# A change to a kernel

A Trainium2 kernel in raw Bass. Each change is traced through the code before it is run; then its result is given, and at the end why.

## The inputs

From the reference program:

~~~python
kernel_name = 'mk_adaln_d1_jaxref_r8_70c74a'
_drawn_inputs = setup_inputs
def setup_inputs(seed: int=0):
    np.random.seed(seed)
    _w = jnp.asarray
    def _L0_attn_setup():
        import math
        import jax, jax.numpy as jnp
        import numpy as np
        HEADS = 16
        key = jax.random.key(seed)
        k1, k2, k3, k4, k5 = jax.random.split(key, 5)
        B, S, D = (2, 256, 128)
        return {'x': jax.random.normal(k1, (B, S, D), dtype=jnp.float32), 'Wqkv': jax.random.normal(k2, (3 * D, D), dtype=jnp.float32) * (1.0 / math.sqrt(D)), 'bqkv': jax.random.normal(k3, (3 * D,), dtype=jnp.float32) * 0.02, 'Wo': jax.random.normal(k4, (D, D), dtype=jnp.float32) * (1.0 / math.sqrt(D)), 'bo': jax.random.normal(k5, (D,), dtype=jnp.float32) * 0.02}
    _L0_attn_in = _L0_attn_setup()
    def _L0_ffn_setup():
        import jax, jax.numpy as jnp
        import numpy as np
        K_TOP = 2
        key = jax.random.key(seed)
        k1, k2, k3 = jax.random.split(key, 3)
        B, S, H, E = (4, 256, 128, 8)
        hidden_states = jax.random.normal(k1, (B, S, H), dtype=jnp.float32)
        router_w = jax.random.normal(k2, (E, H), dtype=jnp.float32) * 0.02
        expert_weights = jax.random.normal(k3, (E, H, H), dtype=jnp.float32) * 0.02
        return {'hidden_states': hidden_states, 'router_w': router_w, 'expert_weights': expert_weights}
    _L0_ffn_in = _L0_ffn_setup()
    _L0_c = _w((lambda *s: np.random.randn(*s).astype(np.float32) * 0.05)(4, 128))
    _L0_wmod = _w((lambda *s: np.random.randn(*s).astype(np.float32) * 0.05)(128, 6 * 128) * 128 ** (-0.5))
    _d = {'L0_attn_x': _L0_attn_in['x'], 'L0_attn_Wqkv': _L0_attn_in['Wqkv'], 'L0_attn_bqkv': _L0_attn_in['bqkv'], 'L0_attn_Wo': _L0_attn_in['Wo'], 'L0_attn_bo': _L0_attn_in['bo'], 'L0_ffn_router_w': _L0_ffn_in['router_w'], 'L0_ffn_expert_weights': _L0_ffn_in['expert_weights'], 'L0_c': _L0_c, 'L0_wmod': _L0_wmod}
    _x0 = _d['L0_attn_x']
    _d['L0_attn_x'] = jax.random.normal(jax.random.fold_in(jax.random.key(seed), 1), (4, 1024, 128), dtype=_x0.dtype)
    del _x0
    return _d
def setup_inputs(seed=0):
    import zlib
    import numpy as np
    out = dict(_drawn_inputs(seed))
    spreads = {}
    factors = {'L0_attn_bqkv': 26.499, 'L0_attn_bo': 8.0}
    for name, (base, spread) in spreads.items():
        noise = np.random.default_rng([zlib.crc32(name.encode()), seed]).standard_normal(out[name].shape)
        drawn = base * np.exp(spread * noise) if base else spread * noise
        out[name] = jnp.asarray(drawn.astype(out[name].dtype))
    for name, factor in factors.items():
        out[name] = (out[name] * factor).astype(out[name].dtype)
    return out
~~~

## The kernel

This version passes the check below. Parts that the changes do not touch are left out, as marked.

~~~python
from contextlib import ExitStack
import concourse.bass as bass
from concourse import mybir
ALU = mybir.AluOpType
ACT = mybir.ActivationFunctionType
AX = mybir.AxisListType
F32 = mybir.dt.float32
F32R = mybir.dt.float32r
U32 = mybir.dt.uint32
I32 = mybir.dt.int32
P = 128
HEADS = 16
# ... lines 13 to 19 left out
SHIFT_ROW = 32
STACK_ROWS = 34
SETUP_CT, SETUP_SILU, SETUP_WQKV, SETUP_MOD, SETUP_COLUMNS, SETUP_ALL = 1, 4, 5, 6, 10, 11
def reached(eng, sem, count):
    if not isinstance(count, int) or count > 0:
        eng.wait_ge(sem, count)
def reached_apart(eng, sem, count, past, past_count):
    if not isinstance(count, int):
        count = eng.to_reg(count)
        eng.wait_ge(past, past_count)
    reached(eng, sem, count)
def spread(ap, axis, n):
    ap = ap.unsqueeze(axis)
    shape = list(ap.shape)
    shape[axis] = n
    return ap.broadcast_to(shape)
def adaln_block(nc, x, Wqkv, bqkv, Wo, bo, router_w, expert_w, c, wmod, out):
    B, S, D = x.shape
    hd = D // HEADS
    J = HEADS
    R = S // HEADS
    G = P // R
    T = B * S // P
    TB = S // P
    NE = router_w.shape[0]
    TOK = R * J
    KT = TOK // P
    HALF = TOK // 2
    JH = J // 2
    SCALE = float(hd) ** -0.5
    assert D == P and hd == 8 and G == 2 and HALF == 512 and T % 2 == 0
# ... lines 51 to 56 stand in the diff
            return ctx.enter_context(nc.sbuf_tensor(name, shape, dt))
        def sem(name):
            return ctx.enter_context(nc.semaphore(name))
        x_all = sb("x_all", [P, T, D])
        out_all = sb("out_all", [P, T, D])
        ident = sb("ident", [P, P])
        wqkv_in = sb("wqkv_in", [P, 3, D])
        wo_in = sb("wo_in", [P, D])
        router_in = sb("router_in", [NE, D])
# ... lines 66 to 68 left out
        bqkv_rows = sb("bqkv_rows", [P, 3 * D])
        bo_rows = sb("bo_rows", [P, D])
# ... lines 71 to 78 stand in the diff
        c_exp1 = sb("c_exp1", [P, B])
        c_sig = sb("c_sig", [P, B])
        siluT = sb("siluT", [P, B])
        mod_tab = sb("mod_tab", [P, T, 4])
        gate_flag = sb("gate_flag", [P, 2 * B])
        gate_sign = sb("gate_sign", [P, 2 * B])
# ... lines 85 to 101 stand in the diff
        rstd1 = sb("rstd1", [P, 1])
        xhat = sb("xhat", [P, D])
# ... lines 104 to 115 stand in the diff
        bounds = sb("bounds", [P, 2])
        half = sb("half", [P, 2])
# ... lines 118 to 122 left out
        key_stack = sb("key_stack", [P, 2, G, J, R], F32R)
# ... lines 124 to 126 left out
        max_neg = sb("max_neg", [P, G * KT])
        max_hi = sb("max_hi", [P, G * KT], F32R)
# ... lines 129 to 137 stand in the diff
        moments2 = sb("moments2", [P, 2])
        var_eps2 = sb("var_eps2", [P, 1])
        rstd2 = sb("rstd2", [P, 1])
        x1hat = sb("x1hat", [P, D])
        h2T = sb("h2T", [P, P])
# ... lines 143 to 165 left out
        ps_scores = ctx.enter_context(nc.psum_tensor("ps_scores", [P, G, TOK], F32))
# ... lines 167 to 181 stand in the diff
            qkT_done qk_hi_done qk_parts_done values_done
# ... lines 183 to 189 stand in the diff
            coef0_done coef1_done coef_done
            base_done mix4_done mix2_done mixed_done out_done
        """.split()
        ev = {n: sem(n) for n in names}
        scores_ready = [[sem(f"scores_ready_{k}_{g}") for g in range(G)] for k in range(KT)]
        probs_ready = [[sem(f"probs_ready_{k}_{g}") for g in range(G)] for k in range(KT)]
        pv_done = [sem(f"pv_done_{k}") for k in range(KT)]
        experts_done = [sem(f"experts_done_{k}") for k in range(2)]
        weighted_done = [sem(f"weighted_done_{k}") for k in range(2)]
# ... lines 199 to 212 stand in the diff
        def times(eng, t, n):
            return t * n if isinstance(t, int) else eng.to_reg(t * n)
# ... lines 215 to 218 left out
        def _(sp):
# ... lines 220 to 224 left out
            for h in range(2):
                sp.dma_start(bqk_cols[h * R:(h + 1) * R, 0:1], bias_parts[0, h], allow_slow_non_contiguous=True).then_inc(bias_cols_loaded, 16)
# ... lines 227 to 232 stand in the diff
                reached(sp, k_loaded, loaded_before)
# ... lines 234 to 240 left out
            def read_stacks(u1, parity, scores_before):
# ... lines 242 to 253 left out
                for h in range(2):
                    rows = q_scr[h].rearrange("a (d i) c -> (a d) (i c)", d=hd)
                    for rep in range(2):
                        p0 = h * 64 + rep * 16
                        sp.dma_start(queries[p0:p0 + 16, parity].rearrange("p i g r -> p (i g r)"),
# ... lines 259 to 270 stand in the diff
                dst = out_tiles[w] if isinstance(w, int) else out_tiles[bass.ds(w, 1)]
                if isinstance(w, int):
                    sp.dma_start(dst, src).then_inc(out_stored, 16)
# ... lines 274 to 288 stand in the diff
        def _(pool):
            g = nc.gpsimd
            g.memset(ident[:], 0.0).then_inc(ident0, 1)
# ... lines 292 to 294 left out
            for e in range(NE):
# ... lines 296 to 302 stand in the diff
            pool.wait_ge(pool_consts, 1)
            for n in range(G):
                g.memset(head_far[n * R:(n + 1) * R, n:n + 1], 0.0).then_inc(pool_consts, 1)
                pool.wait_ge(pool_consts, 2 + n)
            def rstd(u1, stats, var_eps, out_, done_in, done_var, done_out):
                reached_apart(pool, ev[done_in], u1, x_rest, 16)
                g.tensor_scalar(var_eps[:], stats[:, 1:2], EPS, 1.0, ALU.add, ALU.mult).then_inc(ev[done_var], 1)
                reached(pool, ev[done_var], u1)
                g.tensor_tensor(out_[:], var_eps[:], minus_half[:], ALU.pow).then_inc(ev[done_out], 1)
            def squares_of_tile(u1):
                reached(pool, ev["qkT_done"], u1)
                flat, src = squares[:].rearrange("p c t -> p (c t)"), qkT[:].rearrange("p c t -> p (c t)")
                g.tensor_tensor(flat, src, src, ALU.mult).then_inc(ev["squares_done"], 1)
            def bounds_of_tile(u1, parity):
# ... lines 317 to 328 left out
                g.tensor_scalar(minus_if[:], span[:], SPAN_MAX, -1.0 / SCALE, ALU.is_le, ALU.mult).then_inc(ev["bounded_done"], 1)
# ... lines 330 to 339 stand in the diff
                    p0 = 64 * h + SHIFT_ROW
                    rows = slice(p0, p0 + 2)
                    g.tensor_scalar(query_stack[rows, parity].rearrange("p i g r -> p (i g r)"),
                                    ones_col[rows, :].broadcast_to([2, JH * G * R]), shift[rows, :], row_mask[rows, :],
                                    ALU.mult, ALU.mult).then_inc(ev["shift_rows_done"], 1)
                reached_apart(pool, ev["shift_rows_done"], rows_count, x_rest, 16)
            rstd(1, moments1, var_eps1, rstd1, "moments1_done", "var1_done", "rstd1_done")
# ... lines 347 to 358 stand in the diff
                pool.wait_ge(setup_dve, SETUP_ALL)
# ... lines 360 to 369 left out
                g.tensor_tensor(dst, src, bias, ALU.add).then_inc(ev["x_gated_done"], 1)
            def mix(w, w1):
# ... lines 372 to 380 left out
                if isinstance(w, int):
                    g.tensor_tensor(out_all[:, w, :], base[:], mixed[:], ALU.add).then_inc(ev["out_done"], 1)
                else:
# ... lines 384 to 407 stand in the diff
                mix(T - 1, T)
            tiles(pool, tile, last)
        @block.scalar
# ... lines 411 to 416 stand in the diff
            def tile(t, parity, before, after):
                t1 = plus(act, t, 1)
                for k in range(KT):
                    for g in range(G):
                        reached(act, scores_ready[k][g], t1)
# ... lines 422 to 430 stand in the diff
                for _ in range(n):
# ... lines 432 to 450 left out
            def setup_columns():
                pe.wait_ge(setup_dve, SETUP_MOD)
                for chunk in range(2, 6):
# ... lines 454 to 463 stand in the diff
                                          gate_cols[:, n:n + 1].broadcast_to([P, P]), ident[:], start=True, stop=True)
                mm.then_inc(setup_pe, 1)
            def a_transpose(u1):
                reached(pe, ev["xhat_done"], u1)
                nc.tensor.transpose(ps_a[:, 0:P], xhat[:], ident[:]).then_inc(ev["xhatT_done"], 1)
            def a_project(u1):
# ... lines 470 to 478 left out
            def a_norms(u1):
                reached(pe, ev["squares_done"], u1)
                for n in range(2):
                    mm = nc.tensor.matmul(ps_a[:, n * J:(n + 1) * J], squares[:, n, :], head_sum[:, n, :], start=True, stop=True)
                mm.then_inc(ev["norms_done"], 1)
            def a_normT(u1):
                reached(pe, ev["norm_max_done"], u1)
# ... lines 486 to 492 stand in the diff
                reached(pe, k_loaded, loaded)
# ... lines 494 to 534 left out
            def weigh(t, t1, parity, k):
# ... lines 536 to 538 left out
                for g in range(G):
                    reached(pe, probs_ready[k][g], t1)
                    for h in range(2):
                        q = 32 * (2 * g + h)
                        mm = nc.tensor.matmul(ps_attn[q:q + 32, :], values[:, parity, g, k, :],
# ... lines 544 to 572 stand in the diff
                nc.tensor.matmul(ps_c[:, 1, 0:NE], h2T[:], routerT[:], start=True, stop=True).then_inc(ev["logits_done"], 1)
            def c_experts(w, w1, pair):
# ... lines 575 to 580 stand in the diff
                e0, n = pair * NE // 4, (pair % 2) * 2 * D
# ... lines 582 to 585 left out
                mm = nc.tensor.matmul(ps_c[:, pair // 2, n:n + 2 * D], h2T[:], rhs, start=True, stop=True)
                if pair % 2:
                    mm.then_inc(experts_done[pair // 2], 1)
# ... lines 589 to 595 stand in the diff
                        m_stage(t1, 1 - parity, t1)
                    for g in range(G):
                        if k < KT - 1:
                            scores(t1, parity, k + 1, g, t1)
# ... lines 600 to 648 stand in the diff
                for pair in range(4):
                    c_experts(w, T, pair)
            setup_first()
# ... lines 652 to 658 stand in the diff
            a_norm_spread(1)
# ... lines 660 to 662 left out
            a_transpose(2)
# ... lines 664 to 676 stand in the diff
            v = nc.vector
            def step(ins):
                step.n += 1
                ins.then_inc(setup_dve, 1)
                dve.wait_ge(setup_dve, step.n)
# ... lines 682 to 689 stand in the diff
                reached_apart(dve, ev["stats1_done"], u1, x_rest, 16)
                v.bn_aggr(moments1[:], stats1[:]).then_inc(ev["moments1_done"], 1)
# ... lines 692 to 696 left out
                v.tensor_scalar(dst, src, moments1[:, 0:1], rstd1[:], ALU.subtract, ALU.mult).then_inc(ev["xhat_done"], 1)
            def mod_col(u, k):
                return mod_tab[:, u, k:k + 1] if isinstance(u, int) else \
                    mod_tab[:, bass.ds(u, 1), k:k + 1].rearrange("p a k -> p (a k)")
# ... lines 701 to 728 left out
            def a_norm_top(u1):
                reached(dve, ev["normT_done"], u1)
                v.tensor_reduce(norm_top[:], ps_a[0:2 + G, 0:P], AX.X, ALU.max).then_inc(ev["norm_top_done"], 1)
                reached(dve, ev["norm_top_done"], u1)
                v.tensor_scalar(norm_diag[:], norm_mix[:], norm_top[:], None, ALU.mult).then_inc(ev["norm_diag_done"], 1)
# ... lines 734 to 740 stand in the diff
            def m_stage(u, parity, is_bounded):
                with dve.If(is_bounded == 0):
# ... lines 743 to 753 left out
                    for h in range(2):
                        rows = slice(64 * h + SHIFT_ROW, 64 * h + SHIFT_ROW + 2)
                        v.tensor_copy(query_stack[rows, parity].rearrange("p i g r -> p g i r"),
                                      ps_scores[rows, :, 0:HALF].rearrange("p g (i r) -> p g i r", r=R)).then_inc(m_taken, 1)
# ... lines 758 to 780 stand in the diff
                v.bn_aggr(moments2[:], stats2[:]).then_inc(ev["moments2_done"], 1)
            def c_x1hat(w1):
                reached(dve, ev["rstd2_done"], w1)
                reached(dve, ev["moments2_done"], w1)
                v.tensor_scalar(x1hat[:], x1[:], moments2[:, 0:1], rstd2[:], ALU.subtract, ALU.mult)\
# ... lines 786 to 792 stand in the diff
                v.max(top_logits[:], ps_c[:, 1, 0:NE]).then_inc(ev["top_logits_done"], 1)
                reached(dve, ev["top_logits_done"], w1)
                v.tensor_scalar(logits0[:], ps_c[:, 1, 0:NE], top_logits[:, 0:1], None, ALU.subtract)\
                    .then_inc(ev["logits0_done"], 1)
            def c_router_top(w1):
# ... lines 798 to 827 left out
            def c_base(w, w1):
                b = batch_of(dve, w)
                reached(dve, ev["bias_w_done"], w1)
                reached(dve, ev["out_done"], w)
                gate = gates[:, b, :] if isinstance(b, int) else gates[:, bass.ds(b, 1), :].rearrange("p a d -> p (a d)")
                v.scalar_tensor_tensor(out=base[:], in0=gate, scalar=bias_w[:], in1=x1[:], op0=ALU.mult,
                                       op1=ALU.add).then_inc(ev["base_done"], 1)
            def c_weigh(w1, n):
                reached(dve, experts_done[n], w1)
                reached(dve, ev["coef_done"], w1)
                v.tensor_tensor(weighted[:, 4 * n:4 * n + 4, :], ps_c[:, n, :].rearrange("p (e d) -> p e d", d=D),
                                spread(coef[:, 4 * n:4 * n + 4], 2, D), ALU.mult).then_inc(weighted_done[n], 1)
# ... lines 840 to 847 stand in the diff
            def tile(t, parity, before, after):
                u, u1, w = plus(dve, t, 1), plus(dve, t, 2), plus(dve, t, -1)
# ... lines 850 to 905 stand in the diff
                c_logits(T)
# ... lines 907 to 917 left out
            dve.wait_ge(setup_pe, 1)
# ... lines 919 to 932 stand in the diff
            step(v.tensor_tensor(siluT[:], cT[:], c_sig[:], ALU.mult))
# ... lines 934 to 955 left out
            for odd in range(2):
                ins = v.tensor_copy(bv[odd * R:(odd + 1) * R], bq[odd * R:(odd + 1) * R, odd, :, 2, :])
# ... lines 958 to 971 stand in the diff
            step(v.tensor_tensor(gate_size[:].rearrange("p (k b) -> p k b", k=2), gate_ps,
                                 gate_sign[:].rearrange("p (k b) -> p k b", k=2), ALU.mult))
            step(v.scalar_tensor_tensor(out=gate_cols[:], in0=gate_size[:], scalar=GATE_MIN, in1=gate_sign[:],
# ... lines 975 to 985 stand in the diff
_OUTS = [((4, 1024, 128), "float32")]
# ... lines 987 to 1004 left out
~~~

## The check

Each version is built for the chip and then run in the instruction-level simulator with its race detector on. The run must end, and the outputs must be finite and agree with the reference within bounds. A version can fail by a data race, a semaphore race, a deadlock, NaN or inf, wrong values, a read of memory that it has not written, or a refusal by the build. The simulator fills memory that was never written with NaN and refuses most reads of bytes that still belong to an earlier tile.

## Change 1, to the kernel above

~~~diff
--- before.py
+++ after.py
@@ -51,6 +51,7 @@
     x_tiles = x.rearrange("b s d -> (b s) d").rearrange("(t p) d -> p t d", p=P)
     out_tiles = out.rearrange("b s d -> (b s) d").rearrange("(t p) d -> t p d", p=P)
     k_scr = nc.dram_tensor("k_scr", [G, 2, P, R], F32, kind="Internal").ap()
+    a_scr = nc.dram_tensor("a_scr", [J, hd + 1, G, R], F32, kind="Internal").ap()
     q_scr = nc.dram_tensor("q_scr", [2, 3, P // 2, P], F32, kind="Internal").ap()
     with ExitStack() as ctx:
         def sb(name, shape, dt=F32):
@@ -71,8 +72,7 @@
         wqkT = sb("wqkT", [P, 2, D])
         wvT = sb("wvT", [P, 2, KT, hd])
         bqk_cols = sb("bqk_cols", [P, 2])
-        wo_perm = sb("wo_perm", [P, 2, R])
-        woT = sb("woT", [R, 2, D])
+        woT = sb("woT", [P, D])
         routerT = sb("routerT", [P, NE])
         cT = sb("cT", [P, B])
         c_exp = sb("c_exp", [P, B])
@@ -85,17 +85,18 @@
         gate_size = sb("gate_size", [P, 2 * B])
         gate_cols = sb("gate_cols", [P, 2 * B])
         gates = sb("gates", [P, B, D])
-        wo_gated = sb("wo_gated", [R, 2, B, D])
+        wo_gated = sb("wo_gated", [P, B, D])
         bo_gated = sb("bo_gated", [P, B, D])
         experts_gated = sb("experts_gated", [P, B, NE, D])
         bv = sb("bv", [P, KT, hd])
         expert_ids = sb("expert_ids", [P, NE])
         minus_half = sb("minus_half", [P, 1])
-        ones_rows = sb("ones_rows", [2 + G, P])
+        ones_rows = sb("ones_rows", [2 + G, P], F32R)
         ones_col = sb("ones_col", [P, 1])
         row_mask = sb("row_mask", [P, 1])
-        head_sum = sb("head_sum", [P, 2, J])
-        norm_mix = sb("norm_mix", [2 + G, 3])
+        head_rows = sb("head_rows", [P, 2, J])
+        head_sum = sb("head_sum", [P, 2, J], F32R)
+        norm_mix = sb("norm_mix", [2 + G, 4])
         stats1 = sb("stats1", [P, 6])
         moments1 = sb("moments1", [P, 2])
         var_eps1 = sb("var_eps1", [P, 1])
@@ -104,12 +105,12 @@
         hT = sb("hT", [P, P])
         qkT = sb("qkT", [P, 2, P])
         qk_parts = sb("qk_parts", [P, 2, 2, P], F32R)
-        squares = sb("squares", [P, 2, P])
+        squares = sb("squares", [P, 2, P], F32R)
         key_min = sb("key_min", [P, 1])
         head_far = sb("head_far", [P, G])
         norm_max = sb("norm_max", [P, 2 + G])
         norm_top = sb("norm_top", [2 + G, 1])
-        norm_diag = sb("norm_diag", [2 + G, 3])
+        norm_diag = sb("norm_diag", [2 + G, 4], F32R)
         norm_all = sb("norm_all", [P, 3])
         products = sb("products", [P, 2])
         bounds_cut = sb("bounds_cut", [P, 2])
@@ -129,9 +130,10 @@
         max_parts = sb("max_parts", [P, G * KT, 2])
         probs = sb("probs", [P, 2, G, TOK])
         attn = sb("attn", [P, 8, R])
-        sums_inv = sb("sums_inv", [P, 4, 4])
-        vals = sb("vals", [P, G, R])
-        valsT = sb("valsT", [R, 2, P])
+        attnT = sb("attnT", [P, P])
+        sums = sb("sums", [P, P])
+        sums_inv = sb("sums_inv", [P, P])
+        valsT = sb("valsT", [P, P])
         x_gated = sb("x_gated", [P, D])
         x1 = sb("x1", [P, D])
         stats2 = sb("stats2", [P, 6])
@@ -167,15 +169,16 @@
         ps_attn = ctx.enter_context(nc.psum_tensor("ps_attn", [P, 512], F32))
         ps_a = ctx.enter_context(nc.psum_tensor("ps_a", [P, 512], F32))
         ps_c = ctx.enter_context(nc.psum_tensor("ps_c", [P, 2, 512], F32))
-        x_first, x_rest, c_loaded, wmod_loaded, w_loaded, bqkv_loaded, small_loaded, experts_loaded = (
-            sem("x_first"), sem("x_rest"), sem("c_loaded"), sem("wmod_loaded"), sem("w_loaded"), sem("bqkv_loaded"),
+        x_first, x_early, x_rest, c_loaded, wmod_loaded, w_loaded, bqkv_loaded, small_loaded, experts_loaded = (
+            sem("x_first"), sem("x_early"), sem("x_rest"), sem("c_loaded"), sem("wmod_loaded"), sem("w_loaded"), sem("bqkv_loaded"),
             sem("small_loaded"), sem("experts_loaded"))
         bias_cols_loaded = sem("bias_cols_loaded")
         out_stored = sem("out_stored")
         k_written, q_written, k_loaded, q_loaded = sem("k_written"), sem("q_written"), sem("k_loaded"), sem("q_loaded")
+        a_written, a_loaded = sem("a_written"), sem("a_loaded")
         ident0, ident_ready, pool_consts = sem("ident0"), sem("ident_ready"), sem("pool_consts")
         dve_consts = sem("dve_consts")
-        setup_dve, setup_pe, setup_act, bv_ready, wo_permuted = sem("setup_dve"), sem("setup_pe"), sem("setup_act"), sem("bv_ready"), sem("wo_permuted")
+        setup_dve, setup_pe, setup_act, bv_ready, stack_ones = sem("setup_dve"), sem("setup_pe"), sem("setup_act"), sem("bv_ready"), sem("stack_ones")
         experts_are_gated = sem("experts_are_gated")
         names = """
             stats1_done moments1_done var1_done rstd1_done xhat_done xhatT_done hT_done qkv_ps_done
@@ -183,7 +186,7 @@
             squares_done norms_done key_min_done norm_max_done normT_done norm_top_done norm_diag_done norm_spread_done
             norm_all_done products_done bounds_cut_done bounds_done span_done sigma_done bounded_done
             shift_done shift_rows_done
-            attn_saved attnT_done sums_inv_done vals_done valsT_ps_done valsT_done attn_proj_done x_gated_done x1_done
+            attn_saved sums_inv_done valsT_done attn_proj_done x_gated_done x1_done
             stats2_done moments2_done var2_done rstd2_done x1hat_done x1hatT_done h2T_done logits_done
             top_logits_done logits0_done router_exp_done router_inv_done router_p_done top_p_done top_id_done
             top_idf_done pair_sum_done pair_eps_done pair_inv_done pair_w_done pair_pw_done bias_w_done
@@ -199,14 +202,14 @@
         M_PE, M_DVE = G * KT + 1, G * KT + 3 + 2
         m_scores, m_taken = sem("m_scores"), sem("m_taken")
         def tiles(eng, tile, last):
-            tile(0, 0, before=0, after=2)
-            tile(1, 1, before=1, after=2)
-            with eng.Fori(2, T - 2, 2) as i:
-                even = nc.s_assert_within(i, 2, T - 4, skip_runtime_bounds_check_because="i goes up by twos from 2")
-                tile(even, 0, before=2, after=2)
-                tile(even + 1, 1, before=2, after=2)
-            tile(T - 2, 0, before=2, after=1)
-            tile(T - 1, 1, before=2, after=0)
+            for t in range(4):
+                tile(t, t % 2, before=t, after=2)
+            with eng.Fori(4, T - 2, 2) as i:
+                even = nc.s_assert_within(i, 4, T - 4, skip_runtime_bounds_check_because="i goes up by twos from 4")
+                tile(even, 0, before=3, after=2)
+                tile(even + 1, 1, before=3, after=2)
+            tile(T - 2, 0, before=3, after=1)
+            tile(T - 1, 1, before=3, after=0)
             last()
         def plus(eng, t, n):
             return t + n if isinstance(t, int) else eng.snap(t + n)
@@ -227,6 +230,10 @@
             sp.dma_start(bqk_cols[:, 1:2], bqkv.rearrange("(j c d o) -> c d j o", c=3, d=hd, o=1)[1],
                          allow_slow_non_contiguous=True).then_inc(bias_cols_loaded, 16)
             sp.dma_start(bqkv_rows[:], bqkv.partition_broadcast(P)).then_inc(bqkv_loaded, 16)
+            sp.dma_start(x_all[:, 1:4, :], x_tiles[:, 1:4, :]).then_inc(x_early, 16)
+            sp.dma_start(wo_in[:], Wo).then_inc(small_loaded, 16)
+            sp.dma_start(router_in[:], router_w).then_inc(small_loaded, 16)
+            sp.dma_start(bo_rows[:], bo.partition_broadcast(P)).then_inc(small_loaded, 16)
             def write_parts(u1):
                 loaded_before = times(sp, plus(sp, u1, -1), 64)
                 reached(sp, ev["qk_parts_done"], u1)
@@ -259,12 +266,25 @@
                                      rows[8 * rep:8 * rep + 16]).then_inc(q_loaded, 16)
             write_parts(1)
             read_stacks(1, 0, None)
-            sp.dma_start(x_all[:, 1:T, :], x_tiles[:, 1:T, :]).then_inc(x_rest, 16)
-            sp.dma_start(wo_in[:], Wo).then_inc(small_loaded, 16)
-            sp.dma_start(router_in[:], router_w).then_inc(small_loaded, 16)
-            sp.dma_start(bo_rows[:], bo.partition_broadcast(P)).then_inc(small_loaded, 16)
+            write_parts(2)
+            sp.dma_start(x_all[:, 4:T, :], x_tiles[:, 4:T, :]).then_inc(x_rest, 16)
             sp.dma_start(experts_in[:], expert_w.rearrange("e h o -> h e o")).then_inc(experts_loaded, 16)
-            write_parts(2)
+            def write_attn(w1):
+                loaded_before = times(sp, plus(sp, w1, -1), 32)
+                reached(sp, ev["attn_saved"], w1)
+                reached(sp, a_loaded, loaded_before)
+                for g in range(G):
+                    for h in range(2):
+                        q = 32 * (2 * g + h)
+                        sp.dma_start(a_scr[8 * h:8 * h + 8, :, g, :].rearrange("j m r -> m j r"), attn[q:q + hd + 1]).then_inc(a_written, 16)
+            def read_attn(w1):
+                vals_before = plus(sp, w1, -1)
+                written = times(sp, w1, 64)
+                reached(sp, a_written, written)
+                reached(sp, ev["valsT_done"], vals_before)
+                rows = a_scr.rearrange("j m g r -> j m (g r)")
+                sp.dma_start(sums[:], rows[:, hd:hd + 1].broadcast_to([J, hd, P])).then_inc(a_loaded, 16)
+                sp.dma_start(attnT[:], rows[:, 0:hd]).then_inc(a_loaded, 16)
             def store(w):
                 reached(sp, ev["out_done"], plus(sp, w, 1))
                 src = out_all[:, w, :] if isinstance(w, int) else out_all[:, bass.ds(w, 1), :]
@@ -274,15 +294,21 @@
                 else:
                     sp.dma_start(dst.rearrange("t p d -> p t d"), src).then_inc(out_stored, 16)
             def tile(t, parity, before, after):
+                if before:
+                    write_attn(t)
                 if after:
                     read_stacks(plus(sp, t, 2), 1 - parity, t)
-                if (after == 2):
+                if before:
+                    read_attn(t)
+                if before == 3:
+                    store(plus(sp, t, -3))
+                if after == 2:
                     write_parts(plus(sp, t, 3))
-                if before == 2:
-                    store(plus(sp, t, -2))
             def last():
-                store(T - 2)
-                store(T - 1)
+                write_attn(T)
+                read_attn(T)
+                for w in range(T - 3, T):
+                    store(w)
             tiles(sp, tile, last)
             sp.wait_ge(out_stored, 16 * T)
         @block.gpsimd
@@ -296,7 +322,7 @@
                 g.memset(expert_ids[:, e:e + 1], float(e))
             for n in range(G):
                 g.memset(head_far[:, n:n + 1], FAR)
-            g.memset(ones_rows[:], 1.0)
+            g.memset(ones_rows[:].bitcast(F32), 1.0)
             g.memset(ones_col[:], 1.0)
             g.memset(half[:], 0.5)
             g.memset(minus_half[:], -0.5).then_inc(pool_consts, 1)
@@ -330,10 +356,12 @@
                 reached(pool, ev["sigma_done"], u1)
                 reached(pool, ev["bounded_done"], u1)
                 g.tensor_tensor(shift[:], sigma[:], minus_if[:], ALU.mult).then_inc(ev["shift_done"], 1)
-            def shift_rows_of_tile(u1, parity, scores_before, root_before):
+            def shift_rows_of_tile(u1, parity, scores_before, squares_before):
                 rows_count = times(pool, u1, 2)
-                reached_apart(pool, ev["rstd2_done"], root_before, x_rest, 16)
+                if scores_before is not None:
+                    scores_before = times(pool, scores_before, 1)
                 reached_apart(pool, ev["shift_done"], u1, x_rest, 16)
+                reached(pool, ev["squares_done"], squares_before)
                 if scores_before is not None:
                     reached(pool, scores_ready[KT - 1][G - 1], scores_before)
                 for h in range(2):
@@ -347,12 +375,8 @@
             squares_of_tile(1)
             pool.wait_ge(dve_consts, 1)
             bounds_of_tile(1, 0)
-            shift_rows_of_tile(1, 0, None, 0)
-            pool.wait_ge(x_rest, 16)
+            shift_rows_of_tile(1, 0, None, 1)
             rstd(2, moments1, var_eps1, rstd1, "moments1_done", "var1_done", "rstd1_done")
-            pool.wait_ge(small_loaded, 16 * 3)
-            g.tensor_copy(wo_perm[:].rearrange("p q (a d) -> p q a d", d=hd),
-                          wo_in[:].rearrange("p (a q d) -> p q a d", q=2, d=hd)).then_inc(wo_permuted, 1)
             squares_of_tile(2)
             def gated_experts():
                 pool.wait_ge(experts_loaded, 16)
@@ -384,24 +408,24 @@
                     g.tensor_tensor(out_all[:, bass.ds(w, 1), :], base[:].rearrange("p (a d) -> p a d", a=1),
                                     mixed[:].rearrange("p (a d) -> p a d", a=1), ALU.add).then_inc(ev["out_done"], 1)
             def tile(t, parity, before, after):
-                w, u1 = plus(pool, t, -1), plus(pool, t, 2)
+                w, u1, n1 = plus(pool, t, -1), plus(pool, t, 2), plus(pool, t, 3)
+                if after == 2:
+                    rstd(n1, moments1, var_eps1, rstd1, "moments1_done", "var1_done", "rstd1_done")
+                if before == 3:
+                    mix(plus(pool, t, -3), plus(pool, t, -2))
+                if after:
+                    bounds_of_tile(u1, 1 - parity)
+                if after == 2:
+                    squares_of_tile(n1)
+                if after:
+                    shift_rows_of_tile(u1, 1 - parity, t, n1 if after == 2 else u1)
                 if before:
                     gated_x(w, t)
-                if after == 2:
-                    rstd(plus(pool, t, 3), moments1, var_eps1, rstd1, "moments1_done", "var1_done", "rstd1_done")
-                if after:
-                    bounds_of_tile(u1, 1 - parity)
-                if before:
                     rstd(t, moments2, var_eps2, rstd2, "moments2_done", "var2_done", "rstd2_done")
-                if after:
-                    shift_rows_of_tile(u1, 1 - parity, t, t)
-                if after == 2:
-                    squares_of_tile(plus(pool, t, 3))
-                if before == 2:
-                    mix(plus(pool, t, -2), w)
-                if not before:
+                else:
                     gated_experts()
             def last():
+                mix(T - 3, T - 2)
                 gated_x(T - 1, T)
                 rstd(T, moments2, var_eps2, rstd2, "moments2_done", "var2_done", "rstd2_done")
                 mix(T - 2, T - 1)
@@ -411,6 +435,11 @@
         def _(act):
             act.wait_ge(setup_dve, SETUP_CT)
             nc.scalar.activation(c_exp[:], cT[:], ACT.Exp, scale=-1.0).then_inc(setup_act, 1)
+            act.wait_ge(pool_consts, 1)
+            for h in range(2):
+                rows = slice(64 * h + SHIFT_ROW, 64 * h + STACK_ROWS)
+                nc.scalar.activation(key_stack[rows].rearrange("p n g j r -> p (n g j r)"),
+                                     ones_col[rows, :].broadcast_to([2, 2 * TOK * G]), ACT.Copy).then_inc(stack_ones, 1)
             def router(w1):
                 reached(act, ev["logits0_done"], w1)
                 nc.scalar.activation(router_exp[:], logits0[:], ACT.Exp, accum_out=router_sum[:]).then_inc(ev["router_exp_done"], 1)
@@ -422,9 +451,12 @@
                         reached(act, pv_done[(k - 2) % KT], t if k < 2 else t1)
                         nc.scalar.activation(probs[:, k % 2, g, :], ps_scores[:, g, :], ACT.Exp, scale=SCALE)\
                             .then_inc(probs_ready[k][g], 1)
-                    if k == 6 and before:
-                        router(t)
-            tiles(act, tile, lambda: router(T))
+                    if k == 3 and before >= 2:
+                        router(plus(act, t, -1))
+            def last():
+                router(T - 1)
+                router(T)
+            tiles(act, tile, last)
         @block.tensor
         def _(pe):
             def keep_warm(n):
@@ -454,10 +486,7 @@
                     modulation(chunk)
                 pe.wait_ge(small_loaded, 16 * 3)
                 nc.tensor.transpose(ps_attn[:, P:P + NE], router_in[:], ident[0:NE, 0:NE])
-                pe.wait_ge(wo_permuted, 1)
-                for odd in range(2):
-                    mm = nc.tensor.transpose(ps_attn[0:R, (2 + odd) * P:(3 + odd) * P], wo_perm[:, odd, :], ident[:])
-                mm.then_inc(setup_pe, 1)
+                nc.tensor.transpose(ps_attn[:, 2 * P:3 * P], wo_in[:], ident[:]).then_inc(setup_pe, 1)
             def setup_gates(k):
                 for n in (2 * k, 2 * k + 1):
                     mm = nc.tensor.matmul(ps_c[:, n // B, (n % B) * D:(n % B + 1) * D],
@@ -486,7 +515,7 @@
                 nc.tensor.transpose(ps_a[0:2 + G, 0:P], norm_max[:], ident[:]).then_inc(ev["normT_done"], 1)
             def a_norm_spread(u1):
                 reached(pe, ev["norm_diag_done"], u1)
-                nc.tensor.matmul(ps_a[:, 0:3], ones_rows[:], norm_diag[:], start=True, stop=True)\
+                nc.tensor.matmul(ps_a[:, P:P + 4], ones_rows[:], norm_diag[:], start=True, stop=True)\
                     .then_inc(ev["norm_spread_done"], 1)
             def m_stage(u, parity, probs_before):
                 loaded = times(pe, plus(pe, u, 1), 64)
@@ -544,29 +573,14 @@
                                               probs[:, k % 2, g, h * HALF:(h + 1) * HALF],
                                               start=(k == 0), stop=(k == KT - 1), tile_position=(0, q))
                 mm.then_inc(pv_done[k], 1)
-            def c_attnT(w, w1):
-                reached_apart(pe, ev["attn_saved"], w1, setup_dve, SETUP_ALL)
-                for pair in range(4):
-                    mm = nc.tensor.transpose(ps_a[:, pair * P:(pair + 1) * P],
-                                             attn[:, 2 * pair:2 * pair + 2, :].rearrange("p j r -> p (j r)"), ident[:])
-                mm.then_inc(ev["attnT_done"], 1)
-            def c_valsT(w1):
-                reached_apart(pe, ev["vals_done"], w1, setup_dve, SETUP_ALL)
-                for g in range(G):
-                    mm = nc.tensor.transpose(ps_a[0:R, g * P:(g + 1) * P], vals[:, g, :], ident[:])
-                mm.then_inc(ev["valsT_ps_done"], 1)
             def c_project(w, w1):
-                reached(pe, ev["valsT_done"], w1)
-                reached(pe, weighted_done[0], w)
+                reached_apart(pe, ev["valsT_done"], w1, setup_dve, SETUP_ALL)
                 b = batch_of(pe, w)
-                for odd in range(2):
-                    rhs = wo_gated[:, odd, b, :] if isinstance(b, int) else \
-                        wo_gated[:, odd, bass.ds(b, 1), :].rearrange("p a d -> p (a d)")
-                    mm = nc.tensor.matmul(ps_c[:, 0, 0:D], valsT[:, odd, :], rhs, start=(odd == 0), stop=(odd == 1))
-                mm.then_inc(ev["attn_proj_done"], 1)
+                rhs = wo_gated[:, b, :] if isinstance(b, int) else wo_gated[:, bass.ds(b, 1), :].rearrange("p a d -> p (a d)")
+                nc.tensor.matmul(ps_a[:, P:2 * P], valsT[:], rhs, start=True, stop=True).then_inc(ev["attn_proj_done"], 1)
             def c_h2T(w1):
                 reached(pe, ev["x1hat_done"], w1)
-                nc.tensor.transpose(ps_c[:, 0, P:2 * P], x1hat[:], ident[:]).then_inc(ev["x1hatT_done"], 1)
+                nc.tensor.transpose(ps_a[:, 2 * P:3 * P], x1hat[:], ident[:]).then_inc(ev["x1hatT_done"], 1)
             def c_logits(w, w1):
                 reached(pe, ev["h2T_done"], w1)
                 reached(pe, weighted_done[1], w)
@@ -575,6 +589,7 @@
                 if pair == 0:
                     reached(pe, ev["h2T_done"], w1)
                     pe.wait_ge(experts_are_gated, 1)
+                    reached(pe, weighted_done[0], w)
                 elif pair == 2:
                     reached(pe, ev["logits0_done"], w1)
                 b = batch_of(pe, w)
@@ -589,7 +604,7 @@
             def tile(t, parity, before, after):
                 t1, u1 = plus(pe, t, 1), plus(pe, t, 2)
                 w, w2 = plus(pe, t, -1), plus(pe, t, -2)
-                front = (after == 2)
+                front = after == 2
                 n1 = plus(pe, t, 3) if front else None
                 for k in range(KT):
                     if k == KT - 1 and after:
@@ -600,49 +615,40 @@
                         elif after:
                             scores(u1, 1 - parity, 0, g, t1)
                     weigh(t, t1, parity, k)
-                    if k == 0:
-                        if before == 2:
-                            c_experts(w2, w, 2)
+                    if k == 1:
+                        if before >= 2:
+                            c_logits(w2, w)
+                            c_experts(w2, w, 0)
                         if after:
                             reached(pe, ev["values_done"], u1)
+                            a_norm_spread(u1)
+                        if front:
+                            a_transpose(n1)
+                    if k == 3:
+                        if before >= 2:
+                            c_experts(w2, w, 1)
+                        if front:
                             reached(pe, ev["norm_all_done"], u1)
-                        if before:
-                            c_attnT(w, t)
-                    if k == 1:
-                        if before == 2:
-                            c_experts(w2, w, 3)
-                        if before:
-                            c_valsT(t)
-                    if k == 2:
+                            a_project(n1)
+                    if k == 5:
+                        if before >= 2:
+                            c_experts(w2, w, 2)
+                        if front:
+                            a_norms(n1)
                         if before:
                             c_project(w, t)
-                        if front:
-                            a_transpose(n1)
-                    if k == 3 and front:
-                        a_project(n1)
-                    if k == 4 and before:
-                        c_h2T(t)
-                    if k == 5:
-                        if before:
-                            c_logits(w, t)
-                        if front:
-                            a_norms(n1)
-                    if k == 6:
-                        if before:
-                            c_experts(w, t, 0)
+                    if k == 7:
                         if front:
                             a_normT(n1)
-                    if k == 7:
                         if before:
-                            c_experts(w, t, 1)
-                        if front:
-                            a_norm_spread(n1)
+                            c_h2T(t)
+                        if before >= 2:
+                            c_experts(w2, w, 3)
             def last():
                 w = T - 1
-                c_experts(w - 1, T - 1, 2)
-                c_attnT(w, T)
-                c_experts(w - 1, T - 1, 3)
-                c_valsT(T)
+                c_logits(w - 1, T - 1)
+                for pair in range(4):
+                    c_experts(w - 1, T - 1, pair)
                 c_project(w, T)
                 c_h2T(T)
                 c_logits(w, T)
@@ -652,7 +658,7 @@
             a_transpose(1)
             pe.wait_ge(setup_dve, SETUP_WQKV)
             a_project(1)
-            pe.wait_ge(dve_consts, 1)
+            pe.wait_ge(dve_consts, 2)
             pe.wait_ge(pool_consts, 1 + G)
             a_norms(1)
             a_normT(1)
@@ -664,13 +670,13 @@
             pe.wait_ge(setup_dve, SETUP_COLUMNS)
             for pair in range(B):
                 setup_gates(pair)
+            a_project(2)
+            pe.wait_ge(stack_ones, 2)
             m_stage(0, 0, None)
             for g in range(G):
                 scores(1, 0, 0, g, None)
-            a_project(2)
             a_norms(2)
             a_normT(2)
-            a_norm_spread(2)
             tiles(pe, tile, last)
         @block.vector
         def _(dve):
@@ -682,8 +688,6 @@
             step.n = 0
             v.memset(values[:, :, :, :, hd + 1:32], 0.0)
             v.memset(values[:, :, :, :, hd:hd + 1], 1.0)
-            for h in range(2):
-                v.memset(key_stack[64 * h + SHIFT_ROW:64 * h + SHIFT_ROW + 2].rearrange("p n g j r -> p (n g j r)").bitcast(F32), 1.0)
             def a_moments(u, u1):
                 src = x_all[:, u, :] if isinstance(u, int) else x_all[:, bass.ds(u, 1), :]
                 v.bn_stats(stats1[:], src).then_inc(ev["stats1_done"], 1)
@@ -734,7 +738,7 @@
             def a_norm_all(u1):
                 reached(dve, ev["norm_spread_done"], u1)
                 reached(dve, ev["shift_done"], plus(dve, u1, -1))
-                v.tensor_copy(norm_all[:], ps_a[:, 0:3]).then_inc(ev["norm_all_done"], 1)
+                v.tensor_copy(norm_all[:], ps_a[:, P:P + 3]).then_inc(ev["norm_all_done"], 1)
             def load_bounded(u1, parity):
                 reached_apart(dve, ev["bounded_done"], u1, x_rest, 16)
                 return dve.value_load(bounded_int[0:1, parity, :], min_val=0, max_val=1)
@@ -758,23 +762,20 @@
                 with dve.Else():
                     dve.sem_inc(m_taken, M_DVE)
             def c_save(w1):
+                written_before = times(dve, plus(dve, w1, -1), 64)
                 reached(dve, pv_done[KT - 1], w1)
+                reached(dve, a_written, written_before)
                 v.tensor_copy(attn[:].rearrange("p j r -> p (j r)"), ps_attn[:]).then_inc(ev["attn_saved"], 1)
-            def c_vals(w, w1):
-                reached(dve, ev["attnT_done"], w1)
-                ps = ps_a[:].rearrange("p (j c m) -> p j c m", j=4, c=4)
-                v.reciprocal(sums_inv[:], ps[:, :, :, hd]).then_inc(ev["sums_inv_done"], 1)
+            def c_vals(w1):
+                loaded = times(dve, w1, 32)
+                reached(dve, a_loaded, loaded)
+                v.reciprocal(sums_inv[:], sums[:]).then_inc(ev["sums_inv_done"], 1)
                 reached(dve, ev["sums_inv_done"], w1)
-                v.tensor_tensor(vals[:].rearrange("p g (h j d) -> p j (g h) d", h=2, d=hd), ps[:, :, :, 0:hd],
-                                spread(sums_inv[:], 3, hd), ALU.mult).then_inc(ev["vals_done"], 1)
-            def c_valsT(w1):
-                reached(dve, ev["valsT_ps_done"], w1)
-                v.tensor_copy(valsT[:].rearrange("p o (g r) -> p g o r", g=G),
-                              ps_a[0:R, 0:G * P].rearrange("p (g o r) -> p g o r", g=G, o=2)).then_inc(ev["valsT_done"], 1)
+                v.tensor_tensor(valsT[:], attnT[:], sums_inv[:], ALU.mult).then_inc(ev["valsT_done"], 1)
             def c_x1(w1):
                 reached(dve, ev["attn_proj_done"], w1)
                 reached(dve, ev["x_gated_done"], w1)
-                v.tensor_tensor(x1[:], ps_c[:, 0, 0:D], x_gated[:], ALU.add).then_inc(ev["x1_done"], 1)
+                v.tensor_tensor(x1[:], ps_a[:, P:2 * P], x_gated[:], ALU.add).then_inc(ev["x1_done"], 1)
                 reached(dve, ev["x1_done"], w1)
                 v.bn_stats(stats2[:], x1[:]).then_inc(ev["stats2_done"], 1)
                 reached_apart(dve, ev["stats2_done"], w1, x_rest, 16)
@@ -786,7 +787,8 @@
                     .then_inc(ev["x1hat_done"], 1)
             def c_h2T(w, w1):
                 reached(dve, ev["x1hatT_done"], w1)
-                v.tensor_scalar(h2T[:], ps_c[:, 0, P:2 * P], mod_col(w, 3), mod_col(w, 2), ALU.mult, ALU.add)\
+                reached(dve, experts_done[1], w)
+                v.tensor_scalar(h2T[:], ps_a[:, 2 * P:3 * P], mod_col(w, 3), mod_col(w, 2), ALU.mult, ALU.add)\
                     .then_inc(ev["h2T_done"], 1)
             def c_logits(w1):
                 reached_apart(dve, ev["logits_done"], w1, x_rest, 16)
@@ -840,8 +842,7 @@
             def gated_weights():
                 dve.wait_ge(setup_pe, 4 + B)
                 gate1 = ps_c[:, 0, :].rearrange("p (b d) -> p b d", b=B)
-                for odd in range(2):
-                    v.tensor_tensor(wo_gated[:, odd], spread(woT[:, odd, :], 1, B), gate1[0:R], ALU.mult)
+                v.tensor_tensor(wo_gated[:], spread(woT[:], 1, B), gate1, ALU.mult)
                 v.tensor_tensor(bo_gated[:], spread(bo_rows[:], 1, B), gate1, ALU.mult)
                 step(v.tensor_copy(gates[:].rearrange("p b d -> p (b d)"), ps_c[:, 1, :]))
                 assert step.n == SETUP_ALL
@@ -850,56 +851,60 @@
                 n0, n1 = plus(dve, t, 2), plus(dve, t, 3)
                 w2 = plus(dve, t, -2)
                 other = 1 - parity
-                front = (after == 2)
+                front = after == 2
+                if isinstance(t, int) and t == 2:
+                    dve.wait_ge(x_rest, 16)
                 if before:
                     c_save(t)
+                if before >= 2:
+                    c_h2T(w2, w)
                 if after:
-                    a_norm_all(u1)
+                    a_norm_top(u1)
                     a_values(u1, other)
                 if front:
                     a_moments(n0, n1)
-                if before == 2:
-                    c_router_weights(w)
-                    c_base(w2, w)
-                    c_weigh(w, 0)
-                if before:
-                    c_vals(w, t)
+                if before == 3:
+                    c_weigh(w2, 1)
                 if front:
                     a_xhat(n0, n1)
-                if before:
-                    c_valsT(t)
-                if before == 2:
-                    c_weigh(w, 1)
-                if before:
-                    c_x1(t)
+                if before >= 2:
+                    c_logits(w)
+                if after:
+                    a_norm_all(u1)
                 if front:
                     a_hT(n0, n1)
-                if before:
-                    c_x1hat(t)
+                if before >= 2:
+                    c_router_top(w)
                 if front:
                     a_qk(n1)
                 if before:
-                    c_h2T(w, t)
+                    c_vals(t)
+                if before >= 2:
+                    c_router_weights(w)
+                    c_base(w2, w)
                 if before:
-                    c_logits(t)
+                    c_x1(t)
                 if front:
                     a_norm_max(n1)
                 if after:
                     is_bounded = load_bounded(u1, other)
                     m_stage(u, other, is_bounded)
-                if front:
-                    a_norm_top(n1)
                 if before:
-                    c_router_top(t)
+                    c_x1hat(t)
+                if before >= 2:
+                    c_weigh(w, 0)
             def last():
                 w = T - 1
                 c_save(T)
+                c_h2T(w - 1, T - 1)
+                c_weigh(T - 2, 1)
+                c_logits(T - 1)
+                c_router_top(T - 1)
                 c_router_weights(T - 1)
                 c_base(T - 2, T - 1)
                 c_weigh(T - 1, 0)
-                c_vals(w, T)
-                c_valsT(T)
                 c_weigh(T - 1, 1)
+                c_vals(T)
                 c_x1(T)
                 c_x1hat(T)
                 c_h2T(w, T)
@@ -919,14 +924,17 @@
             step(v.tensor_copy(cT[:], ps_attn[:, 0:B]))
             assert step.n == SETUP_CT
             dve.wait_ge(ident_ready, 1)
-            v.tensor_reduce(head_sum[:, 0].rearrange("p (h i) -> p h i", h=2),
+            v.tensor_reduce(head_rows[:, 0].rearrange("p (h i) -> p h i", h=2),
                             ident[:].rearrange("p (h d i) -> p h i d", h=2, d=hd), AX.X, ALU.add)
-            v.tensor_reduce(head_sum[:, 1], ident[:].rearrange("p (d j) -> p j d", d=hd), AX.X, ALU.add)
+            v.tensor_reduce(head_rows[:, 1], ident[:].rearrange("p (d j) -> p j d", d=hd), AX.X, ALU.add)
             v.tensor_copy(norm_mix[:, 0:1], ident[0:2 + G, 0:1])
+            v.tensor_copy(norm_mix[:, 3:4], ident[0:2 + G, 2 + G:3 + G])
             v.tensor_scalar(norm_mix[:, 1:2], ident[0:2 + G, 1:2], SCALE * SCALE, None, ALU.mult)
             v.tensor_scalar(norm_mix[:, 2:3], ident[0:2 + G, 2:3], ident[0:2 + G, 3:4], -SCALE * SCALE, ALU.add, ALU.mult)
             v.tensor_tensor(row_mask[:], ident[:, SHIFT_ROW:SHIFT_ROW + 1], ident[:, 64 + SHIFT_ROW:65 + SHIFT_ROW], ALU.add)\
                 .then_inc(dve_consts, 1)
+            dve.wait_ge(dve_consts, 1)
+            v.tensor_copy(head_sum[:], head_rows[:]).then_inc(dve_consts, 1)
             dve.wait_ge(setup_act, 1)
             step(v.tensor_scalar(c_exp1[:], c_exp[:], 1.0, None, ALU.add))
             step(v.reciprocal(c_sig[:], c_exp1[:]))
@@ -958,14 +966,14 @@
             ins.then_inc(bv_ready, 1)
             dve.wait_ge(bv_ready, 1)
             a_values(1, 0)
-            dve.wait_ge(x_rest, 16)
+            dve.wait_ge(x_early, 16)
             a_moments(1, 2)
             a_xhat(1, 2)
             dve.wait_ge(setup_pe, 4)
             save_modulation(2, 3)
             save_modulation(3, 4)
             v.tensor_copy(routerT[:], ps_attn[:, P:P + NE])
-            v.tensor_copy(woT[:].rearrange("p o d -> p (o d)"), ps_attn[0:R, 2 * P:4 * P])
+            v.tensor_copy(woT[:], ps_attn[:, 2 * P:3 * P])
             gate_ps = ps_attn[:, 0:6 * B].rearrange("p (k c b) -> p k c b", k=2, c=3)[:, :, 2, :]
             step(v.tensor_scalar(gate_flag[:].rearrange("p (k b) -> p k b", k=2), gate_ps, 0.0, 2.0, ALU.is_ge, ALU.mult))
             step(v.tensor_scalar(gate_sign[:], gate_flag[:], -1.0, None, ALU.add))
@@ -975,11 +983,10 @@
                                         op0=ALU.max, op1=ALU.mult))
             assert step.n == SETUP_COLUMNS
             a_hT(1, 2)
-            m_stage(0, 0, load_bounded(1, 0))
             gated_weights()
             a_qk(2)
+            m_stage(0, 0, load_bounded(1, 0))
             a_norm_max(2)
-            a_norm_top(2)
             tiles(dve, tile, last)
 _INS = ["L0_attn_x", "L0_attn_Wqkv", "L0_attn_bqkv", "L0_attn_Wo", "L0_attn_bo", "L0_ffn_router_w",
         "L0_ffn_expert_weights", "L0_c", "L0_wmod"]
~~~

### Trace

1. Hunks, in order.
- New DRAM scratch `a_scr` [16, 9, 2, 64].
- `wo_perm` dropped; `woT` [128,128]; `wo_gated` [128,4,128].
- `ones_rows`, `head_sum`, `squares`, `norm_diag` become F32R; new `head_rows`; `norm_mix`, `norm_diag` widen to 4.
- New `attnT`, `sums`; `sums_inv`, `valsT` [128,128].
- New semaphores `x_early`, `a_written`, `a_loaded`, `stack_ones`.
- `tiles`: t=0..3 unrolled with `before=t`, loop from 4, `before=3`.
- SP: x split into 1:4 (`x_early`) and 4:T (`x_rest`); `write_attn`, `read_attn`; store at t-3.
- Pool: `ones_rows` memset through an F32 bitcast; `shift_rows_of_tile` waits; `wo_perm` copy removed; tile reordered, mix at t-3.
- ACT: writes the ones rows of `key_stack`; router at k==3 for t-1.
- PE: one `wo_in` transpose; spread to `ps_a[:, P:P+4]`; `c_attnT`, `c_valsT` removed; `c_project` to `ps_a[:, P:2P]`; `c_h2T` to `ps_a[:, 2P:3P]`; schedule changed.
- DVE: `key_stack` memset removed; `c_save` waits `a_written`; new `c_vals`; `c_h2T` waits `experts_done[1]`; schedule; setup of `head_sum`, `norm_mix[:, 3:4]`.

2. Numbers: T=32, R=64, J=16, G=2, KT=8. Loop covers 4..29, then 30, 31. `ps_a` is 512 fp32, one bank, so every use of it by two engines needs ordering; the Trainium skill, PSUM — Partial Sum Buffer, says different columns of one bank and quadrant still collide.

3. Attention round trip. `write_attn(w1)`: four DMAs, 64 per trip; source `attn[q:q+9]` is [9,8,64], destination `m j r` is [9,8,64]. `read_attn` waits `a_written` ≥ 64·w1 and adds 32 to `a_loaded`; `c_vals` waits 32·w1. Can later increments meet 64·w1? Trip w1+1 writes wait `a_loaded` ≥ 32·w1, which follows the wait. `attn` overwrite: `c_save` waits 64·(w1-1). `sums`/`attnT` overwrite: `valsT_done` ≥ w1-1. Rows come out (j,d), columns (g,r); `woT` rows are Wo's input index j·8+d. `sums` receives m=8, the ones column of `values`. Both sides hold 16·8·128 elements. Closed by these waits and that of `write_attn` on `attn_saved`.

4. `ps_a` through a middle tile t=5 (u1=7, n1=8, w=4).
- PE tile 4, k=7: `a_normT(7)`, then `c_h2T(4)`. DVE tile 5: `c_h2T(3,4)` waits `x1hatT_done` ≥ 4, then `a_norm_top(7)` reads; both PE writes are complete, matmuls completing in order.
- `a_norm_spread(7)` waits `values_done` ≥ 7, after those DVE reads. `a_transpose(8)` follows on PE.
- `a_norm_all(7)` reads `ps_a[:, P:P+3]` after `norm_spread_done` ≥ 7 only. Is `a_transpose(8)` ordered against it? It waits `xhat_done` ≥ 8, raised by `a_xhat`, earlier on DVE. DVE then runs `c_logits(4)`, waiting `logits_done`, which PE raised before the spread. `a_norm_all` waits for the spread and `shift_done`. `a_transpose(8)` is the next PE instruction after the spread and needs nothing more. No printed wait on `xhatT_done` stands before the `tensor_copy(norm_all[:], ...)`. PE writes columns 0:128 of the bank while DVE reads columns 128:131, all 128 partitions: a bank conflict nothing orders. First occurrence: tile 0, `a_norm_spread(2)`, `a_transpose(3)` against `a_norm_all(2)`. In the passing code `norm_all_done` was waited at k==0, before the transposes; now it is waited at k==3, after `a_transpose`.

5. Does the `shift_done` ≥ u1-1 wait close it? Pool raises that in the previous tile's `bounds_of_tile`, long before; it carries no knowledge of `xhatT_done`. The gap stays open.

6. A second place, k==5: `a_norms(8)` writes columns 0:32, then `c_project(4,5)` writes 128:256 after `valsT_done` ≥ 5. DVE `c_x1(5)` waits `attn_proj_done`, covering both; `a_norm_max(8)` follows. `a_qk(8)` reads precede `squares_done` partly and precede `valsT_done`; `a_norms` waits only `squares_done` ← `qkT_done`; the other reads of `a_qk` lie in lines left out. `a_values(8)` runs in DVE tile 6 and reads what `a_project(8)` wrote; its source is in lines left out, so overwrite by `c_project` or `c_h2T` cannot be judged.

7. k==7: `a_normT(8)` waits `norm_max_done`, after `c_x1`'s read; `c_h2T(5)` waits `x1hat_done`. At tile 30 without front, `c_h2T` is still behind `x1hat_done`. In `last`, `c_project(31,32)` waits `valsT_done` ≥ 32, after DVE `c_h2T(30,31)`. Held.

8. Semaphore cycles. DVE tile t `c_h2T(w2,w)` waits `experts_done[1]` ≥ t-2; PE raises count t-2 at tile t-1, k==7, pair 3 (`c_experts(w2,w,3)` there has w=t-2). That pair follows `c_h2T(t-1)`, fed by DVE tile t-1. `c_weigh(w2,1)` in DVE tile t precedes PE `c_logits` waiting `weighted_done[1]` ≥ t-2. `c_experts` pair 0 waits `weighted_done[0]` ≥ t-2, raised at the end of DVE tile t-1. Pool `mix(t-3,t-2)` raises `out_done` t-2, which `c_base(w2,w)` needs; it follows `c_weigh(w2,1)`. `reached_apart` waits on `x_rest` only for register counts, and DVE waits it at t==2, before `a_moments(4,5)` reads tile 4; tiles 1..3 are behind `x_early`. No cycle among the printed lines.

9. `x1` lifetime. `c_base(t-2,t-1)` reads `x1` in DVE tile t before `c_x1(t)` overwrites; the content is from `c_x1(t-1)`, tile t-2. Correct. The write-after-read on one engine has no semaphore between the two; both stream on DVE in order. `x_gated`: Pool `gated_x(w,t)` comes after `shift_rows`, which needs `squares_done` n1 ← `a_qk`, ahead of `c_x1(t)` on DVE.

10. float32r operands. `squares` is written by Pool with F32R output, `head_sum` and `norm_diag` by DVE, and `key_stack` ones by an ACT Copy, all producing F32R. `ones_rows` is written through `.bitcast(F32)` and read by an F32R matmul; the passing code filled `key_stack` the same way and 1.0 is exact, but whether the build demands a rounded producer the Trainium skill does not say. The spread uses K=4, M=128, N=4; `norm_mix[:, 3:4]` is written with `ident[0:4, 4:5]`, zeros, before `dve_consts`. The reduced precision only touches bounds. Left as an uncertain build risk.

11. `stack_ones`: ACT waits `pool_consts` ≥ 1 for `ones_col`; PE waits 2 before `m_stage(0)`. `pool_consts` ≥ 1 is a threshold later increments follow in order. SP `read_stacks` writes other rows of `key_stack`, lines left out. `head_sum` copy waits `dve_consts` 1; PE waits 2. Pool still waits 1, for `row_mask`.

12. Setup: `a_project(2)` now follows `setup_gates`; its `hT_done` ≥ 2 comes from `a_hT(1,2)`, before `gated_weights`. `a_values(1,0)` precedes it on DVE, via `xhat_done` 2. PE `m_stage(0)` after, DVE `a_qk(2)` then `m_stage`. Consistent.

13. Weighing. Data paths and counts agree; no deadlock appears. The unordered pair of step 4, `a_transpose` writing `ps_a` while `a_norm_all` reads the same bank, exists on every tile with front, first at tile 0. A build refusal over float32r operands would come earlier but is not shown. Forecast: a data race as a PSUM bank conflict.

Verdict before the run: it fails with a data race (chance of passing: 22 in 100).

### Result

The version failed with a data race.

~~~text
PsumBankConflict: PSUM bank conflict (core 0): DVE READ(ps_a) and the earlier PE WRITE(ps_a) both use PSUM bank 5, partitions 0-31, and nothing orders them: the earlier instruction is PE instruction #69 and engine DVE is only synchronized with PE instructions through #68.
Prior Instruction I-1461 :  PE Matmult wait:S[xhat_done]>=3 out=[dt.float32@ps_a_set:[[512, 128], [1, 128]]] in=[dt.float32@ident_set:[[128, 128], [1, 128]], dt.float32@xhat_set:[[128, 128], [1, 128]]] start_tensor_calc=True stop_tensor_calc=True is_transpose=True tile_size=(128, 128) tile_position=(0, 0)  update:S[xhatT_done]++1
Current Instruction I-3585 : DVE TensorCopy wait:S[shift_done]>=1 out=[dt.float32@norm_all_set:[[3, 128], [1, 3]]] in=[dt.float32@ps_a_set+128:[[512, 128], [1, 3]]]  update:S[norm_all_done]++1
~~~

## Trying a fix

Step 4 found this fault. I-1461 is `a_transpose(3)`, PE instruction #69; I-3585 is `a_norm_all(2)`, whose wait on `norm_spread_done` covers PE only through #68. The wait on `norm_all_done` stands at k==3, too late: it must stand between spread and transpose at k==1.

~~~diff
--- before.py
+++ after.py
@@ -624,4 +624,5 @@
                             a_norm_spread(u1)
                         if front:
+                            reached(pe, ev["norm_all_done"], u1)
                             a_transpose(n1)
                     if k == 3:
@@ -629,5 +630,4 @@
                             c_experts(w2, w, 1)
                         if front:
-                            reached(pe, ev["norm_all_done"], u1)
                             a_project(n1)
                     if k == 5:
~~~

The transpose now starts only after the copy out of bank 5 has completed. The new wait closes no printed cycle: `a_norm_all(u1)` needs `xhat_done` work, `logits_done`, the spread and `shift_done` of the previous tile, all ahead of the transpose. Tile T - 2 has no transpose; its `c_project` waits for `valsT_done`, raised after the copy. Left-out reads of `ps_a` in `a_qk` and `a_values`, or a hidden second fault, remain the risk. Chance of passing: 77 in 100.

The patched version failed with a data race.

~~~text
RaceCondition: Single-core race (core 0)
WRITE(x1) without proper synchronization with prior op READ(x1) which is DVE instruction #123, but this WRITE is only synchronized with DVE instructions through #121.
Prior Instruction I-3826 : DVE TensorScalarPtr wait:S[bias_w_done]>=1 out=[dt.float32@base_set:[[128, 128], [1, 128]]] in=[dt.float32@gates_set:[[512, 128], [1, 128]], dt.float32@bias_w_set:[[1, 128], [1, 1]], dt.float32@x1_set:[[128, 128], [1, 128]]] op0=AluOpType.mult reverse0=False op1=AluOpType.add reverse1=False apply_transpose=False is_tensor_scalar_addr=False is_scalar_tensor_tensor=True is_tensor_tensor_scan=False negate_second_output=False  update:S[base_done]++1
[cut]
~~~

### A second try, on top of the first

The first fault is gone: the run passes the bank conflict and meets another that it hid. I-3826, DVE instruction #123, is `c_base(0, 1)`: its wait is `bias_w_done` >= 1, and it reads `x1`. The message is cut before the writer; the next writer of `x1` in tile 2 is `c_x1(2)`. Its waits on `attn_proj_done` and `x_gated_done` rest on DVE work before `c_base`, such as `valsT_done`, so it is covered only through #121. Step 9 trusted queue order on one engine, which is no completion. The change moved `c_base` from before `c_vals` to directly before `c_x1`, so `valsT_done` no longer covers it. The write of `x1` must wait for `base_done` >= w. In `last` `c_vals(T)` still follows `c_base`; the common helper covers both places.

~~~diff
--- before.py
+++ after.py
@@ -773,5 +773,6 @@
                 reached(dve, ev["sums_inv_done"], w1)
                 v.tensor_tensor(valsT[:], attnT[:], sums_inv[:], ALU.mult).then_inc(ev["valsT_done"], 1)
-            def c_x1(w1):
+            def c_x1(w, w1):
+                reached(dve, ev["base_done"], w)
                 reached(dve, ev["attn_proj_done"], w1)
                 reached(dve, ev["x_gated_done"], w1)
@@ -884,5 +885,5 @@
                     c_base(w2, w)
                 if before:
-                    c_x1(t)
+                    c_x1(w, t)
                 if front:
                     a_norm_max(n1)
@@ -906,5 +907,5 @@
                 c_weigh(T - 1, 1)
                 c_vals(T)
-                c_x1(T)
+                c_x1(w, T)
                 c_x1hat(T)
                 c_h2T(w, T)
~~~

`c_base(w2, w)` brings `base_done` to w just before `c_x1(w, t)`, so the wait orders the read ahead of the write. Tile 1 has w = 0 and no wait; `last` has w = 31 after `c_base(30, 31)`. The count can be met by DVE's earlier work, so no cycle arises, and no new register is taken. Other printed overwrites are covered. Left-out lines and the first pass through the loop remain the risk. Chance of passing: 75 in 100.

The patched version passed the check.

The run confirms both waits together: bank 5 and `x1` raise no report in any tile. It shows nothing of a chip, where the patched version was not run. The patch cures both faults and gives up the overlap of `a_transpose(n1)` with the copy into `norm_all`. The second cause ties "#121" to `valsT_done`; that number rests on the left-out lines of `c_router_weights`, which now stands between `c_vals` and `c_base`, so it was a guess. No further place to mend shows in the printed lines.

## Why change 1 failed

The deciding rule is in the Trainium skill, PSUM — Partial Sum Buffer: two engines on one bank and quadrant collide even on disjoint columns. Before the change PE's wait on `norm_all_done` at k == 0 held back every later write of `ps_a`.

The second rule is the check's: a later DVE compute write over bytes that an earlier DVE compute instruction read needs a wait or an explicit drain that covers the read. Before the change `c_vals` followed `c_base`, and `valsT_done` carried that cover to `c_x1`.

A chip is exposed to the first fault too (not run): by that page, an overlap raises `PSUM_COLLISION`, status 1004, and the reader can get wrong data.

The trace in hindsight. The forecast of the kind of failure was right, and step 4 decided it: pair, columns and tile 0 hold.

Step 9 noted the `x1` write after the read by `c_base` and rested on DVE order. The check does not accept that order, and it reported the pair once the first fault was gone; the patched version waits for `base_done` there.

Step 10's doubt is settled for the build: the failing version built, and the patched version keeps the float32r operands. Steps 6 and 11 rested on left-out lines (`a_qk`, `a_values`, `read_stacks`); the patched version keeps the k == 5 schedule and `stack_ones`, and the simulator reported nothing there, which settles nothing about the chip.

To carry over. When a PE wait on a PSUM reader's semaphore is moved later in the schedule, list every PE write to that bank in the reader's quadrants that now comes before the wait, whatever its columns, and find what orders each against the read. When a reader is moved next to the following writer on one engine, find the wait that still covers the read.
